# A change to a kernel

A Trainium2 kernel in raw Bass. Each change is traced through the code before it is run; then its result is given, and at the end why.

## The inputs

From the reference program:

~~~python
kernel_name = 'mk_sandwich_d1_jaxref_r8_4e29d8'
~~~

The reference program's inputs, by name, type and shape:

~~~text
L0_attn_x: float32 [16, 512, 128]
L0_attn_ln_w: float32 [4, 128]
L0_attn_ln_b: float32 [4, 128]
L0_attn_log_dt: float32 [4, 128]
L0_attn_A_re_log: float32 [4, 128, 32]
L0_attn_A_im: float32 [4, 128, 32]
L0_attn_C_re: float32 [4, 128, 32]
L0_attn_C_im: float32 [4, 128, 32]
L0_attn_D_skip: float32 [4, 128]
L0_attn_W_out: float32 [4, 256, 128]
L0_attn_b_out: float32 [4, 256]
L0_ffn_w1: float32 [8, 512, 128]
L0_ffn_w2: float32 [8, 128, 256]
L0_ffn_router_w: float32 [8, 128]
~~~

## The kernel

This version passes the check below. Parts that the changes do not touch are left out, as marked.

~~~python
import concourse.bass as bass
from concourse import mybir
from contextlib import ExitStack
P = 128
NL, H, N = 4, 128, 32
B, L = 16, 512
J = L // P
TILES = J * B
CHUNK = 16
CHUNKS = TILES // CHUNK
PART = 8
NORMS = TILES // PART
QUADS = TILES // 4
DVE_TILES = 1
FIRST_DVE_TILES = 2
NORMS_BEFORE = QUADS * (4 - FIRST_DVE_TILES) + (NL - 1) * QUADS * (4 - DVE_TILES)
# ... lines 17 to 29 stand in the diff
XTS = [(2 * P * tiles + E * (XP - 1)) // XP for _, tiles in SEGMENTS]
FIRSTS = [sum(XTS[:g]) for g in range(SEGS)]
EXPERT_TILES = sum(XTS)
MOST_X = max(XTS)
UNROLL = 4
# ... lines 35 to 40 stand in the diff
SLOTS = 12
# ... lines 42 to 49 stand in the diff
KPAD = 128
KROW = KPAD + L
EPS = 1e-5
F32 = mybir.dt.float32
F16 = mybir.dt.float16
# ... lines 55 to 63 left out
Z_SCALE = 1024.0
K_SCALE = 8192.0
W_SCALE = 256.0
I_SCALE = 16.0
# ... lines 68 to 72 left out
class Steps:
    def __init__(self, eng, sem, base=0):
        self.eng, self.sem, self.base, self.n = eng, sem, base, 0
    def done(self, ins):
        ins.then_inc(self.sem, 1)
# ... lines 78 to 125 stand in the diff
    y_sorted = [nc.dram_tensor(f"y_sorted{g}", [XTS[g] * XP, H], F32) for g in range(SEGS)]
    ctx = ExitStack()
    with ctx:
        def sb(name, shape):
            return ctx.enter_context(nc.sbuf_tensor(name, shape, F32))
        def sem(name):
            return ctx.enter_context(nc.semaphore(name))
        psum = ctx.enter_context(nc.psum_tensor("bank", [P, 8, 512], F32))
        bank = [psum[:, i, :] for i in range(8)]
# ... lines 135 to 158 left out
        ident = sb("ident", [P, P])
# ... lines 160 to 179 left out
        def var_part(p):
            return var[:, p % 2 * PART:(p % 2 + 1) * PART]
        def gate_of(q):
            return psum[:, q % 2 * 2:q % 2 * 2 + 2, :].rearrange("p b (t n) -> p (b t) n", t=2)[:, :, H:2 * H]
# ... lines 184 to 190 stand in the diff
            return buf[:, :, :].rearrange("p c t -> p (c t)")[:, quads[0] * 4:(quads[-1] + 1) * 4]
        par = ln_tmp[:, 4:12, :]
        sm = sb("sm", [P, 16, H])
        d_row = glu_work[:].rearrange("p a b n -> p (a b n)").rearrange("p (h b) -> p h b", h=H)
# ... lines 195 to 223 left out
        at = [0]
        def part(n, *dims):
            piece = toep_flat[:, at[0]:at[0] + n]
            at[0] += n
# ... lines 228 to 235 stand in the diff
        w1_row = toep_flat[:, 0:E * WE].bitcast(F16).rearrange("p (k m) -> p k m", k=2)
        w2_row = toep_flat[:, E * WE:E * WE + E * 2 * H].bitcast(F16)
        equal, left = (part(MOST_CHOICE * E).rearrange("p (t e) -> p t e", e=E) for _ in range(2))
        found = part(MOST_CHOICE).rearrange("p (t o) -> p t o", o=1)
        logits = part(TILES * E).rearrange("p (t e) -> p t e", e=E)
# ... lines 241 to 249 stand in the diff
        slot = part(2 * TILES).bitcast(U32).rearrange("p (k t) -> p k t", k=2)
        eps_of = part(TILES)
        slot_f = part(2 * MOST).rearrange("p (k t) -> p k t", k=2)
        hot_of = part(2 * MOST_CHOICE * E).rearrange("p (k t e) -> p k t e", k=2, e=E)
        place = part(MOST * E).rearrange("p (t e) -> p t e", e=E)
        n_tiles, ends, base = (part(E) for _ in range(3))
        past = part(MOST_X * E).rearrange("p (i e) -> p i e", e=E)
        owner_f = part(MOST_X)
        at[0] = -(-at[0] // 4) * 4
        owner_of = part(EXPERT_TILES).bitcast(I32)
        mask = part(MOST_CHOICE * E // 2).bitcast(BF16).rearrange("p (t e) -> p t e", e=E)
        below = part(P // 2).bitcast(BF16)
        all_ones = part(P // 2).bitcast(BF16)
        xT_dense = part(DENSE_PAIRS * XP).bitcast(F16).rearrange("p (s n) -> p s n", s=DENSE_PAIRS)
        dense_sum = part(4 * len(DENSE) * H).rearrange("p (t h) -> p t h", h=H)
        dense_lead, dense_gate = (part(4 * len(DENSE) * E).rearrange("p (t e) -> p t e", e=E) for _ in range(2))
        tile_no = part(MOST_X)
# ... lines 267 to 272 stand in the diff
                return dense_sum[:, at_d:at_d + n, :]
            c, at_c = divmod(t, CHUNK)
            buf, at_t = (z_tok, ybuf)[c // 2], c % 2 * 2 * CHUNK + k * CHUNK + at_c
            return buf[:, at_t:at_t + n, :]
# ... lines 277 to 305 left out
        s_x2, s_z2, s_z2T, s_z2sb = sem("x_reloaded"), sem("z2_ready"), sem("z2T_psum"), sem("z2T_ready")
# ... lines 307 to 309 left out
        s_logits, s_lread, s_mask = sem("logits"), sem("logits_read"), sem("mask_ready")
        s_prefix, s_slots, s_mc = sem("prefix_psum"), sem("slots_ready"), sem("moe_const")
        s_fill = sem("sorted_zeroed")
        s_ew = [sem(f"expert_weights{i}") for i in range(3)]
        s_scat = [sem(f"scattered{g}") for g in range(SEGS)]
        s_gath = [sem(f"gathered{i}") for i in range(len(PIECES))]
        s_xt = [sem(f"x_tile_loaded{k}") for k in range(RING)]
        s_whi, s_wlo = sem("weights_high"), sem("weights_low")
        s_yt = [sem(f"expert_y_stored{k}") for k in range(RING)]
        s_xT, s_xThi, s_xTsb, s_hid, s_silu, s_inner = (sem("xT_psum"), sem("xT_high"), sem("xT_ready"),
                                                        sem("hidden_psum"), sem("silu_done"), sem("inner_ready"))
        s_ihi, s_ilo, s_yps, s_yout = (sem("inner_high"), sem("inner_low"), sem("expert_y_psum"), sem("expert_y_ready"))
        s_dhi, s_dlow, s_dlead, s_dexp, s_acc = (sem("dense_high"), sem("dense_low"), sem("dense_logits_less_top"),
                                                 sem("dense_exp"), sem("dense_sums"))
# ... lines 324 to 334 left out
        def _(sp):
# ... lines 336 to 406 left out
            sp.wait_ge(s_wlo, 1)
            sp.dma_start(stage[2], w2.rearrange("p e c n -> p e (c n)")).then_inc(s_ew[2], 16)
            def rows(buf, n):
                return buf[n * XP:(n + 1) * XP, :].rearrange("(p t) h -> p (t h)", t=2)
            def load(n):
                g = [n >= first for first in FIRSTS].count(True) - 1
                if n == FIRSTS[g]:
                    sp.wait_ge(s_scat[g], 16 * 2 * SEGMENTS[g][1])
                if n >= RING:
                    sp.wait_ge(s_xT, n - RING + 1)
                sp.dma_start(x_tile[:, n % RING].rearrange("p t h -> p (t h)"),
# ... lines 418 to 431 stand in the diff
                sp.dma_start(out[:, tiles, :], hres[:, tiles, :]).then_inc(s_out, 16)
            sp.wait_ge(s_out, 16 * len(PIECES))
        @block.gpsimd
        def _(pool):
            nc.gpsimd.memset(ln_tmp[:, 0:4, :], 0.0).then_inc(s_const, 1)
            nc.gpsimd.iota(iota[:, 0:NB], pattern=[[1, NB]], base=0, channel_multiplier=0,
                           allow_small_or_imprecise_dtypes=True).then_inc(s_iota, 1)
            nc.gpsimd.memset(ident[:, :], 0.0).then_inc(s_sel, 1)
# ... lines 440 to 450 left out
            nc.gpsimd.affine_select(out=ident[:, :], in_=ident[:, :], compare_op=ALU.not_equal, fill=1.0,
                                    base=0, pattern=[[-1, P]], channel_multiplier=1).then_inc(s_sel, 1)
            nc.gpsimd.affine_select(out=d_sel[:, :, 0:1], in_=d_sel[:, :, 0:1], compare_op=ALU.not_equal, fill=1.0,
                                    base=0, pattern=[[-N, NL], [0, 1]], channel_multiplier=1).then_inc(s_sel, 1)
# ... lines 455 to 461 left out
            def moments_of(steps, quads, stats, sums, diff, m2, s_in):
                n = len(quads) * 4
                first = quads[0] % 4 * 4
# ... lines 465 to 502 left out
            nc.gpsimd.affine_select(out=below, in_=all_ones, compare_op=ALU.is_gt, fill=0.0,
                                    base=0, pattern=[[1, P]], channel_multiplier=-1).then_inc(s_mc, 1)
            last_layer = Steps(pool, s_moment, (NL - 1) * MOMENT_STEPS)
            def h_moments(u):
                pool.wait_ge(s_bn, (NL - 1) * TILES + (PAIRS[u][-1] + 1) * 4)
                moments_of(last_layer, PAIRS[u], stats, sums, diff, m2, s_norm_in)
# ... lines 509 to 531 stand in the diff
                if g == 0 and from_dma == 0:
# ... lines 533 to 539 stand in the diff
            def gather(i):
                first, n = PIECES[i]
                g = [first >= start for start, _ in SEGMENTS].count(True) - 1
# ... lines 543 to 552 stand in the diff
            h_moments(0)
            h_moments(1)
            for u in range(2, 6):
                h_moments(u)
                z2_moments(u - 2)
            h_moments(6)
            scatter(0, 0, 4)
            h_moments(7)
# ... lines 561 to 567 stand in the diff
                gather(i)
        @block.scalar
        def _(act):
# ... lines 571 to 575 left out
            A(sm[:, 3, :], sm[:, 1, :], ACT.Tanh, scale=0.5).then_inc(s_exp1, 1)
            for a in range(NA):
                A(p_mag[:, :, a], sm[:, 1, :], ACT.Exp, scale=float(NB * a)).then_inc(s_pmag_done, 1)
            for b in range(NB):
                A(q_mag[:, :, b], sm[:, 1, :], ACT.Exp, scale=float(b)).then_inc(s_qmag_done, 1)
# ... lines 581 to 583 left out
            A(sm[:, 6, :], sm[:, 4, :], ACT.Sin, scale=0.5).then_inc(s_e2, 1)
            A(sm[:, 7, :], sm[:, 4, :], ACT.Abs).then_inc(s_act, 1)
            act.wait_ge(s_pcyc, 2)
            A(p_sin, p_ang, ACT.Sin, scale=-TURN).then_inc(s_ptrig, 1)
            act.wait_ge(s_act, 1)
            A(sm[:, 8, :], sm[:, 7, :], ACT.Sin, bias=half_pi[:, 0:1], scale=-1.0).then_inc(s_e2, 1)
# ... lines 590 to 592 left out
            A(p_cnt, p_ang, ACT.Sin, bias=half_pi[:, 0:1], scale=-TURN).then_inc(s_ptrig, 1)
            act.wait_ge(s_qcyc, 1)
            A(q_im, q_ang, ACT.Sin, scale=TURN).then_inc(s_qtrig, 1)
# ... lines 596 to 598 left out
            A(q_re, q_ang, ACT.Sin, bias=half_pi[:, 0:1], scale=-TURN).then_inc(s_qtrig, 1)
            def block(g):
                act.wait_ge(s_kps, g + 1)
                for layer in range(NL):
                    rows = slice(layer * N, (layer + 1) * N)
                    for k, src in ((0, cp_re), (1, cp_im)):
                        A(cp_blk[rows, g % 2, k, :, layer, :], src[rows, g * 16:(g + 1) * 16, :],
                          ACT.Copy).then_inc(s_blk, 1)
# ... lines 607 to 697 left out
            def high_weights(i):
# ... lines 699 to 701 left out
                A(pair_of[i][:, 0], stage[i], ACT.Copy, scale=W_SCALE).then_inc(s_whi, 1)
            def normalize_h(q):
                act.wait_ge(s_norm_in, CHUNKS + (NL - 1) * len(UNITS) + q // 2 + 1)
# ... lines 705 to 707 left out
                for k in range(4):
                    A(unit_bufs[q % len(unit_bufs)][:, k, :], hres[:, q * 4 + k, :], ACT.Identity,
                      scale=rstd_q[:, k:k + 1], bias=shift_q[:, k:k + 1]).then_inc(s_norm, 1)
            def normalize_z2(q):
# ... lines 712 to 716 left out
                for k in range(4):
                    A(ybuf[:, q * 4 + k, :], hres[:, q * 4 + k, :], ACT.Identity,
                      scale=rstd_q[:, k:k + 1], bias=shift_q[:, k:k + 1]).then_inc(s_z2, 1)
            def z2T_copy(q):
                act.wait_ge(s_z2T, q + 1)
                if q in DENSE:
                    pairs = slice(2 * DENSE.index(q), 2 * DENSE.index(q) + 2)
                    A(xT_dense[:, pairs, 0:XP], bank[4].rearrange("p (s n) -> p s n", s=2), ACT.Copy, scale=2.0 * Z_SCALE).then_inc(s_dhi, 1)
                if q - 2 in DENSE:
                    act.wait_ge(s_dlow, DENSE.index(q - 2) + 1)
                A(z2T[:, q % 2, :], bank[4], ACT.Copy).then_inc(s_z2sb, 1)
            for q in range(QUADS + 10):
# ... lines 729 to 732 left out
                if q in WEIGHT_STEPS:
                    high_weights(WEIGHT_STEPS.index(q))
                if q >= 10:
                    z2T_copy(q - 10)
                if 4 <= q < QUADS + 4:
                    normalize_h(q - 4)
                if 9 <= q < QUADS + 9:
# ... lines 740 to 777 stand in the diff
                act.wait_ge(s_last_in, i + 1)
                for t in range(first, first + n):
                    y1 = y_of(0, t)[:, 0, :]
                    A(y1, y1, ACT.Identity, scale=all_tiles(rstd_of)[:, t:t + 1],
                      bias=all_tiles(shift_of)[:, t:t + 1]).then_inc(s_last, 1)
        @block.tensor
        def _(pe):
            MM = nc.tensor.matmul
            pe.wait_ge(s_same, NL)
            pe.wait_ge(s_bound_in, 1)
            MM(bank[2][:, 0:H], same_layer, sm[:, 0, :], start=True, stop=True).then_inc(s_bound, 1)
            pe.wait_ge(s_pw, 1)
            pe.wait_ge(s_sel, 5)
            nc.tensor.transpose(bank[3][:, 0:P], sm[:, 0, :], ident[:, :]).then_inc(s_pwT, 1)
            pe.sem_inc(s_kps, 2)
            pe.wait_ge(s_dpad, 1)
            pe.wait_ge(s_qready, 2)
            with pe.Fori(0, 4) as g2:
                for s in range(2):
# ... lines 797 to 800 left out
                    for c in range(16):
                        for k, q in ((0, q_re), (1, q_im)):
                            last = MM(bank[s][0:NL * NA, c * NB:(c + 1) * NB],
# ... lines 804 to 806 left out
                    last.then_inc(s_kps, 1)
            pe.wait_ge(s_ones, 1)
            pe.sem_inc(s_conv, GROUPS)
            pe.wait_ge(s_wts, 16 * 2)
            def convolve(layer):
                pe.wait_ge(s_z, (layer + 1) * QUADS)
                for g in range(GROUPS):
# ... lines 814 to 823 left out
                    last.then_inc(s_conv, 1)
# ... lines 825 to 862 left out
            def z2_transpose(q):
# ... lines 864 to 866 left out
                for t in range(4):
                    last = nc.tensor.transpose(bank[4][:, t * P:(t + 1) * P], ybuf[:, q * 4 + t, :], ident[:, :])
                last.then_inc(s_z2T, 1)
            def route(q):
                c = CHOICE_OF[q]
                pe.wait_ge(s_z2sb, q + 1)
                if q * 4 == CHOICES[c][0] and c > 0:
                    pe.wait_ge(s_lread, c)
                for t in range(4):
                    at_t = (q * 4 + t - CHOICES[c][0]) * E
                    last = MM(bank[5][:, at_t:at_t + E], z2T[:, q % 2, t * P:(t + 1) * P], router_sb[:, :],
                              start=True, stop=True)
                if q in LAST_QUADS:
                    last.then_inc(s_logits, 1)
            def count(c):
                pe.wait_ge(s_mc, 6)
                pe.wait_ge(s_mask, c + 1)
                if c > 0:
                    pe.wait_ge(s_slots, c)
                n = SEGMENTS[c][1]
                skip = SEGMENTS[c][0] - CHOICES[c][0]
                ranks = counts_bank(c)[:, 0:n * E]
                MM(ranks, below, mask[:, skip:skip + n].rearrange("p t e -> p (t e)"), start=True, stop=False)
                for t in range(n - 1):
                    MM(ranks[:, (t + 1) * E:].rearrange("p (t e) -> p t e", e=E), all_ones,
                       mask[:, skip + t:skip + t + 1, :].to_broadcast([P, n - 1 - t, E]), start=False, stop=(t == n - 2))
                for t in range(n):
                    last = MM(counts_bank(c)[:, n * E:n * E + E], all_ones, mask[:, skip + t, :],
                              start=(t == 0), stop=(t == n - 1))
                last.then_inc(s_prefix, 1)
            forward(0)
            for q in range(QUADS + 10):
                if q + 1 < QUADS:
                    forward(q + 1)
                if q >= 10:
                    z2_transpose(q - 10)
                if q < QUADS:
# ... lines 904 to 982 stand in the diff
            TT, STT, TS = V.tensor_tensor, V.scalar_tensor_tensor, V.tensor_scalar
            dve.sem_inc(s_ksb, 2)
            dve.sem_inc(s_glu, 2)
            st = Steps(dve, s_dve)
            def turn_off(out, ang, cnt):
                st.done(TS(cnt, ang, 1.0 / TWO_PI, ROUND, ALU.mult, ALU.add))
                st.after()
                st.done(TS(cnt, cnt, ROUND, None, ALU.subtract))
                st.after()
                st.done(STT(out, cnt, -TWO_PI_HI, ang, ALU.mult, ALU.add))
# ... lines 993 to 1019 left out
            def first_moments(i):
# ... lines 1021 to 1023 left out
                moments(st, lambda k: hres[:, c * CHUNK + k, :], mean_of[:, c], i if i > 0 else None,
                        scale=Z_SCALE if which == "h" else 1.0)
            def first_shift(c):
                dve.wait_ge(s_rstd, c + 1)
                STT(shift_of[:, c], mean_of[:, c], -1.0, rstd_of[:, c], ALU.mult, ALU.mult).then_inc(s_h_in, 1)
# ... lines 1029 to 1333 left out
            def choose(c):
                first, n = CHOICES[c]
                tiles = slice(first, first + n)
                def wide(v):
                    return v.to_broadcast([P, n, E])
                if c == 0:
                    dve.wait_ge(s_mc, 6)
                dve.wait_ge(s_logits, c + 1)
                V.tensor_copy(logits[:, tiles, :], bank[5][:, 0:n * E].rearrange("p (t e) -> p t e", e=E)).then_inc(s_lread, 1)
                dve.wait_ge(s_lread, c + 1)
                values = logits[:, tiles, :]
                if c > 0:
                    dve.wait_ge(s_prefix, c)
                equal_c, found_c = equal[:, 0:n], found[:, 0:n]
                for k in range(2):
                    best, hot = top[:, k, tiles].unsqueeze(2), hot_of[:, k, 0:n]
                    st.done(V.tensor_reduce(best, values, AX.X, ALU.max))
                    st.after()
                    st.done(TT(equal_c, values, wide(best), ALU.is_equal))
                    st.after()
                    st.done(TT(equal_c, equal_c, rank.unsqueeze(1).to_broadcast([P, n, E]), ALU.mult))
                    st.after()
                    st.done(V.tensor_reduce(found_c, equal_c, AX.X, ALU.max))
                    st.after()
                    st.done(TT(hot, equal_c, wide(found_c), ALU.is_equal))
                    st.after()
                    if k == 0:
                        st.done(STT(left[:, 0:n], hot, -1e30, values, ALU.mult, ALU.add))
                        st.after()
                        values = left[:, 0:n]
                TT(mask[:, 0:n], hot_of[:, 0, 0:n], hot_of[:, 1, 0:n], ALU.add).then_inc(s_mask, 1)
                for d, q in enumerate(DENSE):
                    if DENSE_CHOICES[d] == c:
                        quad, quad_d = slice(4 * q, 4 * q + 4), slice(4 * d, 4 * d + 4)
                        TT(dense_lead[:, quad_d], logits[:, quad, :],
                           top[:, 0, quad].unsqueeze(2).to_broadcast([P, 4, E]), ALU.subtract).then_inc(s_dlead, 1)
                        dve.wait_ge(s_mask, c + 1)
                        st.done(V.tensor_copy(dense_gate[:, quad_d], mask[:, 4 * q - first:4 * q - first + 4]))
# ... lines 1372 to 1380 left out
            def leads():
                TT(logits, logits, top[:, 0, :].unsqueeze(2).to_broadcast([P, TILES, E]), ALU.subtract).then_inc(s_lead, 1)
                TT(top[:, 1, :], top[:, 1, :], top[:, 0, :], ALU.subtract).then_inc(s_lead, 1)
# ... lines 1384 to 1388 left out
            def places(g):
                (first, tiles), xt = SEGMENTS[g], XTS[g]
                skip = first - CHOICES[g][0]
                hot_g = hot_of[:, :, skip:skip + tiles]
                dve.wait_ge(s_prefix, g + 1)
                count = counts_bank(g)[:, tiles * E:tiles * E + E]
                st.done(TS(n_tiles, count, 1.0 / XP, (XP - 1.0) / XP - 0.5 + 0.5 / XP, ALU.mult, ALU.add))
                st.after()
                st.done(TS(n_tiles, n_tiles, ROUND, None, ALU.add))
                st.after()
                st.done(TS(n_tiles, n_tiles, ROUND, None, ALU.subtract))
                st.after()
                st.done(V.tensor_tensor_scan(ends, ones8, n_tiles, 0.0, ALU.mult, ALU.add))
                st.after()
                st.done(TT(base, ends, n_tiles, ALU.subtract))
                st.done(TT(past[0:1, 0:xt], tile_no[0:1, 0:xt].unsqueeze(2).to_broadcast([1, xt, E]),
                           ends[0:1].unsqueeze(1).to_broadcast([1, xt, E]), ALU.is_ge))
                st.after()
                st.done(TS(base, base, float(XP), None, ALU.mult))
                st.done(V.tensor_reduce(owner_f[0:1, 0:xt].unsqueeze(2), past[0:1, 0:xt], AX.X, ALU.add))
                st.after()
                st.done(TS(owner_of[0:1, FIRSTS[g]:FIRSTS[g] + xt], owner_f[0:1, 0:xt], E - 1.0, float(WE), ALU.min, ALU.mult))
                ranks = counts_bank(g)[:, 0:tiles * E].rearrange("p (t e) -> p t e", e=E)
                st.done(TT(place[:, 0:tiles], ranks, base.unsqueeze(1).to_broadcast([P, tiles, E]), ALU.add))
                st.after()
                for k in range(2):
                    st.done(TT(hot_g[:, k], hot_g[:, k], place[:, 0:tiles], ALU.mult))
                st.after()
                for k in range(2):
                    st.done(V.tensor_reduce(slot_f[:, k, 0:tiles].unsqueeze(2), hot_g[:, k], AX.X, ALU.add))
                st.after()
                V.tensor_copy(slot[:, :, first:first + tiles], slot_f[:, :, 0:tiles]).then_inc(s_slots, 1)
            for q in range(QUADS + 13):
                if 1 <= q <= QUADS:
                    glu(q - 1)
                    residual(q - 1)
                if q - 1 in WEIGHT_STEPS:
                    low_weights(WEIGHT_STEPS.index(q - 1))
                if 5 <= q < QUADS + 5:
# ... lines 1428 to 1478 stand in the diff
                for k in range(n):
                    st.done(V.bn_stats(stats[:, k, :], y_of(0, first + k)[:, 0, :]))
                if i == 0:
                    token_sums()
                st.after()
                st.done(TT(mean_i, stats[:, 0:n, 1], stats[:, 0:n, 4], ALU.add))
                st.done(TT(diff[:, 0:n], stats[:, 0:n, 1], stats[:, 0:n, 4], ALU.subtract))
# ... lines 1486 to 1494 left out
            def last_shift(i):
                first, n = PIECES[i]
# ... lines 1497 to 1500 left out
                STT(shift_i, mean_i, -1.0, rstd_i, ALU.mult, ALU.mult).then_inc(s_last_in, 1)
            def result(i):
                first, n = PIECES[i]
                tiles = slice(first, first + n)
                dve.wait_ge(s_last, sum(count for _, count in PIECES[:i + 1]))
                TT(hres[:, tiles, :], y_of(0, first, n), hres[:, tiles, :], ALU.add).then_inc(s_res, 1)
# ... lines 1507 to 1514 left out
def kernel(**inputs):
# ... lines 1516 to 1528 left out
    for name, a in zip(_NAMES, laid):
        a = np.ascontiguousarray(a)
        arrays[f"in_{name}"] = a
        args.append(nc.dram_tensor(f"in_{name}", a.shape, mybir.dt.from_np(a.dtype), kind="ExternalInput").ap())
    args.append(nc.dram_tensor("out_0", (P, TILES, H), F32, kind="ExternalOutput").ap())
# ... lines 1534 to 1537 left out
~~~

## The check

Each version is built for the chip and then run in the instruction-level simulator with its race detector on. The run must end, and the outputs must be finite and agree with the reference within bounds. A version can fail by a data race, a semaphore race, a deadlock, NaN or inf, wrong values, a read of memory that it has not written, or a refusal by the build. The simulator fills memory that was never written with NaN and refuses most reads of bytes that still belong to an earlier tile.

## Change 1, to the kernel above

~~~diff
--- before.py
+++ after.py
@@ -17,13 +17,13 @@
 PAIRS = [range(q, q + 2) for q in range(0, QUADS, 2)]
 UNITS = [range(q, q + 2) for q in range(0, QUADS - 2, 2)] + [range(QUADS - 2, QUADS - 1), range(QUADS - 1, QUADS)]
 E, I = 8, 256
-CHOICES = ((0, 12), (12, 20), (32, 16), (48, 16))
+CHOICES = ((0, 12), (12, 24), (36, 20), (56, 8))
 LAST_QUADS = [(first + n) // 4 - 1 for first, n in CHOICES]
 CHOICE_OF = [c for c, (_, n) in enumerate(CHOICES) for _ in range(n // 4)]
 MOST_CHOICE = max(n for _, n in CHOICES)
-DENSE = (3,)
+DENSE = (3, 14, 15)
 DENSE_CHOICES = [CHOICE_OF[q] for q in DENSE]
-SEGMENTS = ((0, 12), (16, 16), (32, 16), (48, 16))
+SEGMENTS = ((0, 12), (16, 20), (36, 20))
 SEGS = len(SEGMENTS)
 MOST = max(n for _, n in SEGMENTS)
 XP = 2 * P
@@ -35,6 +35,10 @@
 RING = 4
 DENSE_PAIRS = 2 * len(DENSE)
 DENSE_STEPS = E * DENSE_PAIRS
+CHOOSE_AT, PLACE_AT = [], []
+for _c, _q in enumerate(LAST_QUADS):
+    CHOOSE_AT.append(max([_q + 10] + PLACE_AT[-1:]))
+    PLACE_AT.append(CHOOSE_AT[-1] + 2)
 NA, NB = 16, 32
 GROUP = 4
 GROUPS = H // GROUP
@@ -42,8 +46,8 @@
 TOEP_SLOTS = SLOTS + 3
 WORK_SLOTS = 8
 Z2_BY_DVE = 2
-GATHERED = [(0, 12), (16, 16), (32, 16), (48, 8), (56, 4), (60, 2), (62, 2)]
-PIECES = [(4 * q, 4) for q in DENSE] + GATHERED
+GATHERED = [(0, 12), (16, 16), (32, 4), (36, 12), (48, 8)]
+PIECES = GATHERED + [(4 * q, 4) for q in DENSE]
 assert sum(n for _, n in PIECES) == TILES
 WEIGHT_STEPS = (19, 20, 22)
 SUM_GROUP, TURN_GROUP, BIAS_LAG = 5, 9, 11
@@ -78,48 +82,50 @@
         self.n += 1
     def after(self):
         self.eng.wait_ge(self.sem, self.base + self.n)
-LOOPED = 4
-TURNS = (EXPERT_TILES - 1 - LOOPED) // UNROLL
+EARLY = 4
+LOOPED = 8
+TURNS = (EXPERT_TILES - 6 - LOOPED) // UNROLL + 1
 LAST_STEPS = LOOPED + TURNS * UNROLL
-STEPS = DENSE_STEPS + EXPERT_TILES
-assert DENSE_STEPS % UNROLL == 0 and (EXPERT_TILES - LOOPED) % UNROLL == 0
-DENSE_LOOPED = 2
-LEAD = 1
+STEPS = EXPERT_TILES + DENSE_STEPS
+LATE = 4
+BURSTS = (4, 4, 3, 2)
 class Step:
     def __init__(self, at, turn=None):
         self.at, self.turn = at, turn
     def __add__(self, d):
         return Step(self.at + d, self.turn)
-    def div(self, base, d, per_turn=UNROLL):
-        there = (self.at - base) // d
+    def div(self, d, per_turn=UNROLL):
+        there = self.at // d
         return there if self.turn is None else self.turn * (per_turn // d) + there
-    def n(self, base=0):
-        return self.div(base, 1)
     @property
-    def tile(self):
-        return self.n(DENSE_STEPS)
+    def n(self):
+        return self.div(1)
+    @property
+    def pair(self):
+        return self.div(2)
+    @property
+    def is_sorted(self):
+        return 0 <= self.at < EXPERT_TILES
     @property
     def dense(self):
-        return 0 <= self.at < DENSE_STEPS
+        return EXPERT_TILES <= self.at < STEPS
     @property
-    def is_sorted(self):
-        return DENSE_STEPS <= self.at < STEPS
-def tile_steps(eng, step, dense_loop):
-    n = 0
-    if dense_loop:
-        for n in range(DENSE_LOOPED):
-            step(Step(n))
-        with eng.Fori(0, DENSE_STEPS // UNROLL - 1) as i:
-            for n in range(DENSE_LOOPED, DENSE_LOOPED + UNROLL):
-                step(Step(n, i))
-        n = DENSE_LOOPED + DENSE_STEPS - UNROLL
-    for n in range(n, DENSE_STEPS + LOOPED):
-        step(Step(n))
+    def dense_at(self):
+        quad, rest = divmod(self.at - EXPERT_TILES, 2 * E)
+        return rest // 2, 2 * quad + rest % 2
+    @property
+    def is_step(self):
+        return 0 <= self.at < STEPS
+def two(s, is_one):
+    return [s + d for d in range(2) if is_one(s + d)]
+def cycles(eng, cycle):
+    for s in range(-EARLY, LOOPED, 2):
+        cycle(Step(s))
     with eng.Fori(0, TURNS) as i:
-        for n in range(DENSE_STEPS + LOOPED, DENSE_STEPS + LOOPED + UNROLL):
-            step(Step(n, i))
-    for n in range(DENSE_STEPS + LAST_STEPS, STEPS + 2):
-        step(Step(n))
+        for s in range(LOOPED, LOOPED + UNROLL, 2):
+            cycle(Step(s, i))
+    for s in range(LAST_STEPS, STEPS + LATE, 2):
+        cycle(Step(s))
 def build(nc, x, a_re_log, a_im, c_re, c_im, log_dt, d_skip, ln_w, ln_b, w_out, b_rows, w1, w2, router, out):
     kd = nc.dram_tensor("kernels_dram", [NL, H, KROW, 2], F16)
     z_sorted = [nc.dram_tensor(f"z_sorted{g}", [(XTS[g] + XTS[g] % 2) * XP, H], F32) for g in range(SEGS)]
@@ -184,7 +190,7 @@
         def value_of(q):
             return psum[:, q % 2 * 2:q % 2 * 2 + 2, :].rearrange("p b (t n) -> p (b t) n", t=2)[:, :, 0:H]
         def counts_bank(c):
-            return bank[6 + c % 2] if c < CHUNKS - 1 else bank[1]
+            return bank[6 + c % 2]
         def all_tiles(buf):
             return buf[:, :, :].rearrange("p c t -> p (c t)")
         def tiles_of(buf, quads):
@@ -228,8 +234,9 @@
             return piece
         w1_16 = part(E * 2 * I).bitcast(F16).rearrange("p (k e n) -> p k e n", k=2, e=E)
         w2_16 = part(E * 2 * H).bitcast(F16).rearrange("p (e k n) -> p k e n", k=2, e=E)
+        tiles_in_out = part(E // 2 * 2 * I)
         stage = [sm[:, :, :].rearrange("p a h -> p (a h)").rearrange("p (e n) -> p e n", e=E // 2),
-                 part(E // 2 * 2 * I).rearrange("p (e n) -> p e n", e=E // 2),
+                 tiles_in_out.rearrange("p (e n) -> p e n", e=E // 2),
                  sm[:, :, :].rearrange("p a h -> p (a h)").rearrange("p (e n) -> p e n", e=E)]
         pair_of = [w1_16[:, :, 0:E // 2], w1_16[:, :, E // 2:E], w2_16]
         WE = 2 * I
@@ -241,9 +248,9 @@
         top = part(2 * TILES).rearrange("p (k t) -> p k t", k=2)
         total = part(TILES)
         z2T = part(1024).rearrange("p (s n) -> p s n", s=2)
-        x_tile = part(RING * 2 * H).rearrange("p (s t h) -> p s t h", s=RING, t=2)
-        xT = part(2 * XP).bitcast(F16).rearrange("p (s n) -> p s n", s=2)
-        y_tile = part(RING * 2 * H).rearrange("p (s n) -> p s n", s=RING)
+        x_tile = tiles_in_out[:, 0:RING * 2 * H].rearrange("p (s t h) -> p s t h", s=RING, t=2)
+        y_tile = tiles_in_out[:, RING * 2 * H:2 * RING * 2 * H].rearrange("p (s n) -> p s n", s=RING)
+        xT = part(RING * XP).bitcast(F16).rearrange("p (s n) -> p s n", s=RING)
         tile_work = glu_work[:].rearrange("p a b n -> p (a b n)").rearrange("p (s n) -> p s n", n=I // P * XP)
         gate_act, inner = tile_work[:, 0:2], tile_work[:, 2:4]
         inner16 = tile_work[:, 4:8].bitcast(F16).rearrange("p s (k n) -> p s k n", k=2)
@@ -267,6 +274,8 @@
         ones8 = part(E)
         rank = part(E)
         assert at[0] <= WORK_SLOTS * GROUP * L, at[0]
+        def y_psum(s):
+            return bank[6 + s.at % 2][:, s.at // 2 % 2 * 2 * H:(s.at // 2 % 2 + 1) * 2 * H]
         def y_of(k, t, n=1):
             if t // 4 in DENSE:
                 at_d = DENSE.index(t // 4) * 4 + t % 4
@@ -418,14 +427,17 @@
                              rows(z_sorted[g], n - FIRSTS[g])).then_inc(s_xt[n % RING], 16)
             def store(n):
                 g = [n >= first for first in FIRSTS].count(True) - 1
-                sp.wait_ge(s_yout, n + 1)
+                sp.wait_ge(s_yout, n // 2 + 1)
                 sp.dma_start(rows(y_sorted[g], n - FIRSTS[g]), y_tile[:, n % RING, :]).then_inc(s_yt[n % RING], 16)
-            LAG = 3
-            for n in range(EXPERT_TILES + RING + LAG):
-                if n < EXPERT_TILES:
-                    load(n)
-                if n >= RING + LAG:
-                    store(n - RING - LAG)
+            sp.wait_ge(s_wlo, 2)
+            LAG = 12
+            for n in range(0, EXPERT_TILES + LAG + 1, 2):
+                for tile in (n, n + 1):
+                    if tile < EXPERT_TILES:
+                        load(tile)
+                for tile in (n - LAG, n - LAG + 1):
+                    if 0 <= tile < EXPERT_TILES:
+                        store(tile)
             for i, (first, n) in enumerate(PIECES):
                 tiles = slice(first, first + n)
                 sp.wait_ge(s_res, i + 1)
@@ -509,23 +521,13 @@
             def z2_moments(u):
                 pool.wait_ge(s_bn2, (PAIRS[u][-1] + 1) * 4)
                 moments_of(last_layer, PAIRS[u], z2_stats, z2_sums, z2_diff, z2_m2, s_z2_in)
-            transfers = [0]
-            def in_step(stored=None):
-                d = transfers[0]
-                transfers[0] += 1
-                if d < 36:
-                    if d % 3 == 0:
-                        pool.wait_ge(s_z2T, min(6 + d // 3, QUADS))
-                    return
-                if stored is None:
-                    step, second = (d - 36) // 2 - LEAD, d % 2
-                else:
-                    step, second = stored
-                if 0 < step < STEPS:
-                    if second == 0:
-                        pool.wait_ge(s_hid, step)
-                    else:
-                        pool.wait_ge(s_yps, step - 1)
+            transfers, burst, left = [0], [0], [0]
+            def in_burst(size, most):
+                if left[0] == 0:
+                    burst[0] += 1
+                    pool.wait_ge(s_hid, min(2 * burst[0], most))
+                    left[0] = size
+                left[0] -= 1
             def scatter(g, from_dma=0, to_dma=None):
                 first, n = SEGMENTS[g]
                 pool.wait_ge(s_slots, g + 1)
@@ -533,7 +535,11 @@
                     pool.wait_ge(s_fill, 16 * SEGS)
                 for i in range(from_dma, 2 * n if to_dma is None else to_dma):
                     k, t = i // n, first + i % n
-                    in_step()
+                    if transfers[0] >= 36:
+                        in_burst(BURSTS[0] if g == 1 else BURSTS[1], (FIRSTS[g] - 6) // 2 * 2 + 2)
+                    elif transfers[0] % 3 == 0:
+                        pool.wait_ge(s_z2T, min(6 + transfers[0] // 3, QUADS))
+                    transfers[0] += 1
                     nc.gpsimd.indirect_dma_start(
                         out=z_sorted[g][:, :], out_offset=bass.IndirectOffsetOnAxis(ap=slot[:, k, t:t + 1], axis=0),
                         in_=ybuf[:, t, :], in_offset=None).then_inc(s_scat[g], 16)
@@ -543,10 +549,10 @@
                 if first == SEGMENTS[g][0]:
                     for m in range(RING):
                         pool.wait_ge(s_yt[m], 16 * len(range(m, FIRSTS[g] + XTS[g], RING)))
+                    burst[0] = max(burst[0], (FIRSTS[g] + XTS[g]) // 2 + 3)
                 for k in range(2):
                     for t in range(first, first + n):
-                        i_g = 2 * (first - SEGMENTS[g][0]) + k * n + t - first
-                        in_step((DENSE_STEPS + FIRSTS[g] + XTS[g] + 2 + i_g // 2, i_g % 2) if 0 < g < SEGS - 1 else None)
+                        in_burst(BURSTS[3] if g == SEGS - 1 else BURSTS[2], STEPS)
                         nc.gpsimd.indirect_dma_start(
                             out=y_of(k, t)[:, 0, :], out_offset=None, in_=y_sorted[g][:, :],
                             in_offset=bass.IndirectOffsetOnAxis(ap=slot[:, k, t:t + 1], axis=0)).then_inc(s_gath[i], 16)
@@ -561,7 +567,7 @@
             scatter(0, 4)
             for g in range(1, SEGS):
                 scatter(g)
-            for i in range(len(DENSE), len(PIECES)):
+            for i in range(len(GATHERED)):
                 if PIECES[i][0] == SEGMENTS[-1][0]:
                     for g, (_, n) in enumerate(SEGMENTS):
                         pool.wait_ge(s_scat[g], 16 * 2 * n)
@@ -740,38 +746,49 @@
                     normalize_z2(q - 9)
             act.wait_ge(s_dlead, len(DENSE))
             A(dense_lead, dense_lead, ACT.Exp, scale=2.0).then_inc(s_dexp, 1)
-            def xT_high(n, at):
-                act.wait_ge(s_xT, n + 1)
-                if at >= 2:
-                    act.wait_ge(s_hid, n + DENSE_STEPS - 1)
-                A(xT[:, at % 2, 0:XP], bank[at % 2][:, 0:XP], ACT.Copy, scale=2.0 * Z_SCALE).then_inc(s_xThi, 1)
-            def step(s):
-                k = s.at % 4
-                if s.at < STEPS:
-                    act.wait_ge(s_hid, s.n() + 1)
-                    A(gate_act[:, k % 2, :], bank[2 + k % 2 * 2][:, :], ACT.Silu,
-                      scale=1.0 / (Z_SCALE * W_SCALE)).then_inc(s_silu, 1)
-                done = s + -2
-                if done.is_sorted:
-                    m = done.at % RING
-                    act.wait_ge(s_yps, done.n() + 1)
-                    if s.turn is not None or done.at >= DENSE_STEPS + RING:
-                        act.wait_ge(s_yt[m], done.div(DENSE_STEPS, RING) * 16)
-                    A(y_tile[:, m, :], bank[6 + m % 2][:, 0:2 * H], ACT.Copy,
-                      scale=1.0 / (I_SCALE * W_SCALE)).then_inc(s_yout, 1)
-                ahead = s + 2
-                if ahead.is_sorted:
-                    xT_high(ahead.tile, ahead.at - DENSE_STEPS)
-                if s.at < STEPS:
-                    if s.dense and s.at >= 4:
-                        act.wait_ge(s_yps, s.n() - 3)
-                    act.wait_ge(s_inner, s.n() + 1)
-                    A(inner16[:, k, 0, :], inner[:, k % 2, :], ACT.Copy,
-                      scale=I_SCALE / (Z_SCALE * W_SCALE)).then_inc(s_ihi, 1)
-            tile_steps(act, step, False)
             act.wait_ge(s_lead, 2)
             A(logits, logits, ACT.Exp, scale=2.0).then_inc(s_lexp, 1)
             A(top[:, 1, :], top[:, 1, :], ACT.Exp, scale=2.0).then_inc(s_lexp, 1)
+            def silu(s):
+                act.wait_ge(s_hid, s.n + 1)
+                A(gate_act[:, s.at % 2, :], bank[2 + s.at % 2 * 2][:, :], ACT.Silu,
+                  scale=1.0 / (Z_SCALE * W_SCALE)).then_inc(s_silu, 1)
+            def inner_high(s):
+                act.wait_ge(s_inner, s.n + 1)
+                A(inner16[:, s.at % 4, 0, :], inner[:, s.at % 2, :], ACT.Copy,
+                  scale=I_SCALE / (Z_SCALE * W_SCALE)).then_inc(s_ihi, 1)
+            def xT_high(tiles):
+                first, n = tiles[0], len(tiles)
+                m = first.at % RING
+                if first.at >= RING:
+                    act.wait_ge(s_hid, (first + (n - RING)).n)
+                act.wait_ge(s_xT, (first + n).n)
+                A(xT[:, m:m + n, 0:XP], bank[m // 2].rearrange("p (s n) -> p s n", s=2)[:, 0:n], ACT.Copy,
+                  scale=2.0 * Z_SCALE).then_inc(s_xThi, 1)
+            def y_out(tiles):
+                first, n = tiles[0], len(tiles)
+                m, half = first.at % RING, first.at // 2 % 2
+                if first.at >= RING:
+                    for j in range(n):
+                        act.wait_ge(s_yt[m + j], first.div(RING) * 16)
+                A(y_tile[:, m:m + n, :], psum[:, 6:6 + n, half * 2 * H:(half + 1) * 2 * H], ACT.Copy,
+                  scale=1.0 / (I_SCALE * W_SCALE)).then_inc(s_yout, 1)
+            def cycle(s):
+                steps = two(s, lambda t: t.is_step)
+                for t in steps:
+                    silu(t)
+                ahead = two(s + EARLY, lambda t: t.is_sorted)
+                if ahead:
+                    xT_high(ahead)
+                if steps and s.at >= LATE:
+                    act.wait_ge(s_yps, (s + (len(steps) - LATE)).n)
+                for t in steps:
+                    inner_high(t)
+                done = two(s + -LATE, lambda t: t.is_sorted)
+                if done:
+                    act.wait_ge(s_yps, (done[-1] + 1).n)
+                    y_out(done)
+            cycles(act, cycle)
             for i, (first, n) in enumerate(PIECES):
                 act.wait_ge(s_var, 2 * CHUNKS + i + 1)
                 A(all_tiles(rstd_of)[:, first:first + n], var[:, 0:n], ACT.Sqrt).then_inc(s_root, 1)
@@ -904,79 +921,76 @@
                     weights(q)
                 if 10 <= q:
                     route(q - 10)
-                    for c in range(SEGS - 1):
-                        if q == max(LAST_QUADS[c] + 11, 14):
+                    for c in range(SEGS):
+                        if q == max(CHOOSE_AT[c] + 1, 14):
                             count(c)
             pe.wait_ge(s_wlo, 3)
             pe.wait_ge(s_dlow, len(DENSE))
-            pe.wait_ge(s_lread, CHUNKS)
+            pe.wait_ge(s_lread, len(CHOICES))
             pe.wait_ge(s_z2sb, QUADS)
-            pe.wait_ge(s_slots, SEGS - 1)
+            pe.wait_ge(s_slots, SEGS)
             PARTS = ((0, 0), (0, 1), (1, 0))
             def transpose_in(s):
-                k = s.at % RING
-                if s.at == DENSE_STEPS + 1:
-                    pe.wait_ge(s_slots, SEGS)
-                pe.wait_ge(s_xt[k], (s.div(DENSE_STEPS, RING) + 1) * 16)
+                m = s.at % RING
+                pe.wait_ge(s_xt[m], (s.div(RING) + 1) * 16)
                 for t in range(2):
-                    last = nc.tensor.transpose(bank[k % 2][:, t * P:(t + 1) * P], x_tile[:, k, t, :], ident[:, :])
+                    at_t = (m % 2 * 2 + t) * P
+                    last = nc.tensor.transpose(bank[m // 2][:, at_t:at_t + P], x_tile[:, m, t, :], ident[:, :])
                 last.then_inc(s_xT, 1)
             experts = {}
             def owners(s, behind, ahead):
                 _, values = nc.values_load_multi_w_load_instructions(
-                    owner_of[0:1, bass.ds(s.tile - behind, behind + ahead)], engines=(mybir.EngineType.PE,), min_val=0,
+                    owner_of[0:1, bass.ds((s + -behind).n, behind + ahead)], engines=(mybir.EngineType.PE,), min_val=0,
                     max_val=(E - 1) * WE, skip_runtime_bounds_check_because="the owner is the minimum with E - 1, times WE")
                 for j in range(behind + ahead):
                     experts[s.at - behind + j] = values[j]
             def expert_of(s):
-                return s.div(0, DENSE_PAIRS) * WE if s.dense else experts[s.at]
-            def step(s):
-                k = s.at % 4
-                if (s + 1).is_sorted:
-                    transpose_in(s + 1)
-                if s.at < STEPS:
-                    at_tile = s.at - DENSE_STEPS
-                    if at_tile == 0:
-                        owners(s, 0, LOOPED)
-                    elif at_tile == LOOPED:
-                        owners(s, LOOPED, UNROLL)
-                    elif at_tile == LAST_STEPS:
-                        owners(s, LOOPED, EXPERT_TILES - LAST_STEPS)
-                    e = expert_of(s)
-                    if s.dense:
-                        xT_s = xT_dense[:, s.at % DENSE_PAIRS]
-                    else:
-                        xT_s = xT[:, k % 2]
-                        pe.wait_ge(s_xTsb, s.tile + 1)
-                    if s.at >= 2:
-                        pe.wait_ge(s_inner, s.n() - 1)
-                    for piece in range(2 * I // P):
-                        out = bank[2 + k % 2 * 2 + piece // 2]
-                        for i, (pw, px) in enumerate(PARTS):
-                            last = MM(out[:, piece % 2 * XP:(piece % 2 + 1) * XP],
-                                      w1_row[:, pw, bass.ds(e + piece * P, P)],
-                                      xT_s[:, px * XP:(px + 1) * XP], start=(i == 0), stop=(i == 2))
-                    last.then_inc(s_hid, 1)
-                done = s + -2
-                if done.at >= 0:
-                    m = done.at % 4
-                    e = expert_of(done)
-                    pe.wait_ge(s_ilo, done.n() + 1)
-                    if done.at < DENSE_STEPS + 2:
-                        pe.wait_ge(s_acc, done.n() + 3)
-                    else:
-                        pe.wait_ge(s_yout, done.tile - 1)
-                    for t in range(2):
-                        for piece in range(I // P):
-                            for i, (px, pw) in enumerate(PARTS):
-                                at_tok = piece * XP + t * P
-                                last = MM(bank[6 + m % 2][:, t * H:(t + 1) * H], inner16[:, m, px, at_tok:at_tok + P],
-                                          w2_row[:, bass.ds(e + (pw * 2 + piece) * H, H)],
-                                          start=(piece == 0 and i == 0), stop=(piece == 1 and i == 2))
-                    last.then_inc(s_yps, 1)
-                if s.at == 1:
-                    count(CHUNKS - 1)
-            tile_steps(pe, step, True)
+                return experts[s.at] if s.is_sorted else s.dense_at[0] * WE
+            def weights_at(s, at, n):
+                e = expert_of(s)
+                return slice(e + at, e + at + n) if s.dense else bass.ds(e + at, n)
+            def first_product(s):
+                xT_s = xT[:, s.at % RING] if s.is_sorted else xT_dense[:, s.dense_at[1]]
+                if s.at >= 2:
+                    pe.wait_ge(s_inner, (s + -1).n)
+                for piece in range(2 * I // P):
+                    out = bank[2 + s.at % 2 * 2 + piece // 2]
+                    for i, (pw, px) in enumerate(PARTS):
+                        last = MM(out[:, piece % 2 * XP:(piece % 2 + 1) * XP],
+                                  w1_row[:, pw, weights_at(s, piece * P, P)],
+                                  xT_s[:, px * XP:(px + 1) * XP], start=(i == 0), stop=(i == 2))
+                last.then_inc(s_hid, 1)
+            def second_product(s):
+                pe.wait_ge(s_ilo, (s + 1).n)
+                before = s + -4
+                if before.is_sorted:
+                    pe.wait_ge(s_yout, before.pair + 1)
+                elif before.dense:
+                    pe.wait_ge(s_acc, before.at - EXPERT_TILES + 1)
+                for t in range(2):
+                    for piece in range(I // P):
+                        for i, (px, pw) in enumerate(PARTS):
+                            at_tok = piece * XP + t * P
+                            last = MM(y_psum(s)[:, t * H:(t + 1) * H], inner16[:, s.at % 4, px, at_tok:at_tok + P],
+                                      w2_row[:, weights_at(s, (pw * 2 + piece) * H, H)],
+                                      start=(piece == 0 and i == 0), stop=(piece == 1 and i == 2))
+                last.then_inc(s_yps, 1)
+            def cycle(s):
+                if s.at in (0, 4):
+                    owners(s, 0, 4)
+                elif s.at == LOOPED:
+                    owners(s, LATE, UNROLL)
+                elif s.at == LAST_STEPS:
+                    owners(s, LATE, EXPERT_TILES - LAST_STEPS)
+                if s.is_sorted:
+                    pe.wait_ge(s_xTsb, s.pair + 1)
+                for t in two(s + EARLY, lambda t: t.is_sorted):
+                    transpose_in(t)
+                for t in two(s + -LATE, lambda t: t.is_step):
+                    second_product(t)
+                for t in two(s, lambda t: t.is_step):
+                    first_product(t)
+            cycles(pe, cycle)
         @block.vector
         def _(dve):
             V = nc.vector
@@ -1428,51 +1442,58 @@
                     add_x(q - 5)
                     if q - 5 in range(Z2_BY_DVE * 4 + 3, QUADS, 4):
                         z2_moments((q - 5) // 4)
-                if q - 10 in LAST_QUADS:
-                    choose(LAST_QUADS.index(q - 10))
-                if q - 12 in LAST_QUADS[:-1]:
-                    places(LAST_QUADS.index(q - 12))
+                if q in PLACE_AT[:SEGS]:
+                    places(PLACE_AT.index(q))
+                if q in CHOOSE_AT:
+                    choose(CHOOSE_AT.index(q))
                 if q - 11 in DENSE:
                     dense_low(DENSE.index(q - 11))
             gates()
-            dve.sem_inc(s_acc, 4)
-            def xT_low(n, k):
-                dve.wait_ge(s_xThi, n + 1)
-                STT(xT[:, k % 2, XP:2 * XP], bank[k % 2][:, 0:XP], 2.0 * Z_SCALE, xT[:, k % 2, 0:XP], ALU.mult, ALU.subtract).then_inc(s_xTsb, 1)
+            leads()
+            def gated(s):
+                dve.wait_ge(s_silu, s.n + 1)
+                if s.at >= 2:
+                    dve.wait_ge(s_ilo, (s + -1).n)
+                TT(inner[:, s.at % 2, :], bank[3 + s.at % 2 * 2][:, :], gate_act[:, s.at % 2, :], ALU.mult).then_inc(s_inner, 1)
+            def inner_low(s):
+                dve.wait_ge(s_ihi, s.n + 1)
+                STT(inner16[:, s.at % 4, 1, :], inner[:, s.at % 2, :], I_SCALE / (Z_SCALE * W_SCALE),
+                    inner16[:, s.at % 4, 0, :], ALU.mult, ALU.subtract).then_inc(s_ilo, 1)
+            def xT_low(tiles):
+                first, n = tiles[0], len(tiles)
+                m = first.at % RING
+                dve.wait_ge(s_xThi, first.pair + 1)
+                STT(xT[:, m:m + n, XP:2 * XP], bank[m // 2].rearrange("p (s n) -> p s n", s=2)[:, 0:n], 2.0 * Z_SCALE,
+                    xT[:, m:m + n, 0:XP], ALU.mult, ALU.subtract).then_inc(s_xTsb, 1)
             def accumulate(s):
-                e, pair = s.at // DENSE_PAIRS, s.at % DENSE_PAIRS
+                (e, pair), d = s.dense_at, s.at - EXPERT_TILES
                 dve.wait_ge(s_yps, s.at + 1)
                 if e > 0:
-                    dve.wait_ge(s_acc, 4 + s.at - DENSE_PAIRS + 1)
+                    dve.wait_ge(s_acc, d - 1)
                 for t in range(2):
                     tile = dense_sum[:, 2 * pair + t, :]
-                    last = STT(tile, bank[6 + s.at % 2][:, t * H:(t + 1) * H], dense_gate[:, 2 * pair + t, e:e + 1], tile, ALU.mult, ALU.add)
+                    last = STT(tile, y_psum(s)[:, t * H:(t + 1) * H], dense_gate[:, 2 * pair + t, e:e + 1], tile, ALU.mult, ALU.add)
                 last.then_inc(s_acc, 1)
-            def step(s):
-                k = s.at % 4
-                if (s + 1).is_sorted:
-                    xT_low((s + 1).tile, k + 1)
-                if (s + -3).dense:
-                    accumulate(s + -3)
-                if 1 <= s.at < STEPS + 1:
-                    dve.wait_ge(s_ihi, s.n())
-                    STT(inner16[:, (k - 1) % 4, 1, :], inner[:, (k - 1) % 2, :], I_SCALE / (Z_SCALE * W_SCALE),
-                        inner16[:, (k - 1) % 4, 0, :], ALU.mult, ALU.subtract).then_inc(s_ilo, 1)
-                if s.at < STEPS:
-                    dve.wait_ge(s_silu, s.n() + 1)
-                    if s.at >= 2:
-                        dve.wait_ge(s_ilo, s.n() - 1)
-                    TT(inner[:, k % 2, :], bank[3 + k % 2 * 2][:, :], gate_act[:, k % 2, :], ALU.mult).then_inc(s_inner, 1)
-                if s.at == DENSE_STEPS - 2:
-                    places(SEGS - 1)
-                    leads()
-            tile_steps(dve, step, False)
+            def cycle(s):
+                steps = two(s, lambda t: t.is_step)
+                for t in steps:
+                    gated(t)
+                ahead = two(s + EARLY, lambda t: t.is_sorted)
+                if ahead:
+                    xT_low(ahead)
+                for t in steps:
+                    inner_low(t)
+                for t in two(s + -LATE, lambda t: t.dense):
+                    accumulate(t)
+            cycles(dve, cycle)
             def weighted_sum(i):
                 first, n = PIECES[i]
                 mean_i = all_tiles(mean_of)[:, first:first + n]
-                if i >= len(DENSE):
+                if i < len(GATHERED):
                     dve.wait_ge(s_gath[i], 16 * 2 * n)
-                for t in range(first, first + n) if i >= len(DENSE) else ():
+                else:
+                    dve.wait_ge(s_acc, (i - len(GATHERED) + 1) * 2 * E)
+                for t in range(first, first + n) if i < len(GATHERED) else ():
                     y1, y2 = (y_of(k, t)[:, 0, :] for k in range(2))
                     st.done(STT(y1, y2, top[:, 1, t:t + 1], y1, ALU.mult, ALU.add))
                 st.after()
~~~

### Trace

1. Hunks in order.
- Constants: `CHOICES`, `DENSE = (3, 14, 15)`, three `SEGMENTS`.
- `CHOOSE_AT`, `PLACE_AT`: loop steps for choose and places.
- `PIECES`: gathered first, dense last.
- `Step`, `cycles`: two steps a cycle, sorted before dense.
- `counts_bank`: banks 6, 7.
- `tiles_in_out`: `stage[1]` aliased with `x_tile`, `y_tile`; `xT` four slots.
- `y_psum`: halves of banks 6, 7.
- SP: `s_wlo`, `LAG = 12`, `s_yout`.
- Pool: `in_burst` on `s_hid`; gather range.
- ACT, PE, DVE cycles: banks 0 to 7, `s_xT`, `s_xThi`, `s_xTsb`, `s_hid`, `s_inner`, `s_ihi`, `s_ilo`, `s_yps`, `s_yout`, `s_acc`.
- `weighted_sum`: `s_gath`, `s_acc`.

2. Numbers. XTS: (3072+2040)//256 = 19, (5120+2040)//256 = 27, 27. FIRSTS = 0, 19, 46; EXPERT_TILES = 73. DENSE_STEPS = 48, STEPS = 121. TURNS = 59//4+1 = 15, LAST_STEPS = 68. LAST_QUADS = 2, 8, 13, 15. CHOOSE_AT = 12, 18, 23, 25; PLACE_AT = 14, 20, 25, 27. Count bank: 20·8+8 = 168 columns; logits 24·8 = 192; both fit.

3. Choose, count, places. DVE: choose at q = 12, 18, 23, 25; places at 14, 20, 25, with places(2) before choose(3), so `hot_of` is read first. PE counts at 14, 19, 24. route(3) at PE q = 13 needs `s_lread` 1, given in choose(0). route(14) at q = 24 needs `s_lread` 3 from choose(2), which needs route(13) and `s_prefix` 2; both come earlier. choose(3) needs `s_prefix` 3, from count(2). No cycle. Quads 14, 15: `q - 2 in DENSE` only concerns quad 5; `dense_low` at q = 25, 26 lies inside range(29). Its body and `gates` are left out.

4. Does the `stage[1]` alias collide? SP waits `s_wlo` 2 before any load. `y_tile` writes follow PE's `s_wlo` 3. Size 2048 = 1024 + 1024. Closed by those waits. Space: 2048 words freed, 512 + 1024 + 1024 and small pieces added.

5. Banks 0/1 and `xT`. Cycle s transposes tiles s+4, s+5 into `bank[m // 2]`, last holding tiles s, s+1 (pair s/2). PE waits `s_xTsb` ≥ s.pair+1: xT_low of that pair, after xT_high, is done. Cycles −4, −2 write banks 0, 1 fresh. xT_high(s+4) waits `s_hid` ≥ s+4+2−4 = s+2, so first products of s, s+1 have read those slots. For tile 72 (n = 1): `s_hid` ≥ 69, `s_xT` ≥ 73. Cycle 68 transposes tile 72 alone, so 73 ends all writes to bank 0. Cycle 72 waits `s_xTsb` 37, the 37th increment.

6. Intra-cycle deadlock? ACT cycle s: silu s, s+1, xT_high, then `s_yps` ≥ s−2, inner_high. PE issues second products s−4, s−3 before the first products, giving s−2. second_product(s−4) needs `s_ilo` s−3 from DVE's cycle s−4, and `s_yout` pair(s−8)+1 from ACT's cycle s−4. All earlier.

7. Banks 6/7 in the sorted phase. `y_psum(s)` is bank 6 + s%2, half s//2%2. ACT's y_out(s−4, s−3) in cycle s reads `psum[:, 6:8, half]`. PE's cycle s+2 writes second products of s−2, s−1 into the other half of the same banks, and its printed wait is `s_yout` for pair (s−6)/2 only. The Trainium skill, PSUM — Partial Sum Buffer, states that different columns of one bank still collide, so another order is needed. Does one exist? second_product(s−2) waits `s_ilo` ≥ s−1, from cycle s−2. The cycle head waits `s_xTsb` ≥ (s+2)/2+1, pair of tiles s+2, s+3, produced in DVE's cycle s−2. `transpose_in(s+6)` waits `s_xt`; the load waits `s_xT` ≥ s+3, and stores of tiles 12 behind. None depends on y_out of ACT's cycle s, which is the last thing in that cycle, after inner_high(s+1).

8. Concrete trip. ACT cycle 4: y_out(0, 1) reads banks 6, 7 columns 0:256. PE cycle 6: second_product(2) writes bank 6 columns 256:512; `before = −2` is neither sorted nor dense, so only `s_ilo` ≥ 3. PE enters cycle 6 directly after first_product(5), while ACT still runs silu(5), xT_high, inner_high, y_out. The reverse order is also absent: y_out waits `s_yps` ≥ 2 only, the earlier wait being `s + (2 − 4)` = 2, and silu waits `s_hid` 6, all cycle 4. `s_inner` comes from DVE, which waits only ACT and `s_ilo`. So TensorE's write and ScalarE's read of bank 6 are unordered in both directions, on all 128 partitions, at disjoint columns. The `start=True` there clears bits, not data, so values in the other half survive; the fault is the bank conflict. The old code had `s_yout` ≥ done.tile − 1, which covered the previous user of that bank; the new wait covers only the same half.

9. Same pattern in the dense phase. accumulate(s−4) on DVE reads one half; second_product(s−2) writes the same bank and waits `s_acc` only for step s−6. Unordered again. accumulate's own wait `s_acc` ≥ d−1 covers step d−2, the same pair; DVE's removed `sem_inc(s_acc, 4)` matches the new counts. At the boundary, y_out(72) on ACT reads bank 6 and accumulate(73) bank 7. Steps 73, 74 have e = 0 for pairs 0, 1.

10. SP against Pool. load(19) comes at n = 18 and needs scatter 1. Transfers 24 to 35 are free, the other 28 form 7 bursts waiting `s_hid` up to min(14, 14). Cycle 12 (hid 14) transposes 16, 17, already loaded. ACT's y_out in cycle 10 (tiles 6, 7) waits `s_yt` for stores 2, 3, issued at n = 14; stores 4, 5 at n = 16. First product 12 needs `s_inner` 11, gated(10), silu(10) after y_out(4, 5), which needs stores 0, 1. First product 13 needs gated(11). Second products 8, 9 need y_out(4, 5). Reached. Scatter 2: 10 bursts up to 34, cap 42, load(46) at n = 46; reachable. Does the LAG loop lock? load(n) waits `s_xT` n−3; store(n−12) needs y_out in cycle n−8, which needs store(n−16), issued earlier. The range ends at n = 84, storing 72.

11. Gathers. Group 0 waits stores up to 18; burst = 12, waits from 26. Group 1 from 54, group 2 from 80 in bursts of 2: 20 bursts reach 118 ≤ 121. `y_of` writes into `ybuf` rows: chunk 2 maps to ybuf 0:32, chunk 3 to 32:64; these start at piece (32, 4), while the wait on all `s_scat` sits at piece (36). Pool ran scatter 2 earlier, but issue is not completion. Piece (32, 4) writes ybuf 0:4 and 16:20, sources of scatters 0 and 1, complete through the stores awaited for group 1. Closed.

12. Owners. Loop: tiles s−4 to s+3; tail: 64 to 72, nine values. `owner_of` is written before `s_slots` 3. Loop waits: y_out `first.div(RING)` at 4 gives (i+1)·16, at 6 likewise; correct for tiles 4+4i, 6+4i. `leads()` now overwrites `logits` after choose(3); the lines after `dense_lead` are left out.

13. Weighing. No deadlock or count error appears. The unordered pair is second_product(2) writing bank 6 against y_out(0, 1) reading it, repeated in every cycle; no semaphore chain orders them on any schedule. The forecast is a data race by PSUM bank conflict. A pass remains only if the detector counts disjoint columns as separate or needs overlap in time.

Verdict before the run: it fails with a data race (chance of passing: 42 in 100).

### Result

The version failed with a data race.

~~~text
PsumBankConflict: PSUM bank conflict (core 0): Activation READ(bank) and the earlier PE WRITE(bank) both use PSUM bank 6, partitions 0-31, and nothing orders them: the earlier instruction is PE instruction #5382 and engine Activation is only synchronized with PE instructions through #5366.
Prior Instruction I-7758 :  PE Matmult out=[dt.float32@bank_set+3456:[[4096, 128], [1, 128]]] in=[dt.float16@toep_set:R[PE_tmp_7742][[49152, 128], [1, 128]], dt.float16@glu_work_set+7040:[[8192, 128], [1, 128]]] start_tensor_calc=False stop_tensor_calc=True tile_size=(128, 128) tile_position=(0, 0)  update:S[expert_y_psum]++1
Current Instruction I-3216 : ACT Activation wait:S[expert_y_psum]>=2 out=[dt.float32@toep_set+7168:[[24576, 128], [1, 512]]] in=[dt.float32@bank_set+3072:[[4096, 128], [512, 2], [1, 256]], 0, 0.000244140625, 0] func=ActivationFunctionType.Copy  update:S[expert_y_ready]++1
~~~

## Trying a fix

Step 8 found it: I-7758, the last matmul of `second_product(2)`, writes bank 6 at +3456 while I-3216, `y_out` of tiles 0 and 1, reads from +3072. `before = s + -4` guards a half, so waits must cover the bank's previous user, `s + -2`; that mends step 9's dense case too.

~~~diff
--- before.py
+++ after.py
@@ -963,5 +963,5 @@
             def second_product(s):
                 pe.wait_ge(s_ilo, (s + 1).n)
-                before = s + -4
+                before = s + -2
                 if before.is_sorted:
                     pe.wait_ge(s_yout, before.pair + 1)
~~~

`second_product(s)` now waits for the `y_out` or `accumulate` of step s - 2, the last reader of its bank, in both phases and at steps 73 to 75. That reader's cycle s + 2 needs only PE's cycle s + 2, and PE waits in cycle s + 4, so no cycle forms. Scatter 1 still reaches `s_hid` 14, since `y_out` of tiles 6 and 7 needs stores issued before load 19. A fault in later phases or left-out lines may still show. Chance of passing: 73 in 100.

The patched version passed the check.

The pass confirms that waiting on step s - 2 orders every conflict the detector sees, though the patched version was not run on a chip. It cures the fault, dense phase included. "needs only PE's cycle s + 2" is false: `y_out` also waits on `s_yt`, set by SP's stores. Given up is the overlap the halves were meant to allow: the next pair's second products can no longer fill one half while the other is read.

## Why change 1 failed

The deciding rule is from the Trainium skill, PSUM — Partial Sum Buffer: two engines on one bank and quadrant collide even at disjoint columns, the run ends with an error and readers mostly get wrong data. A chip would be harmed whenever the accesses overlap (not run). The old kernel was protected by `pe.wait_ge(s_yout, done.tile - 1)`, covering the bank's previous user.

The trace in hindsight. Steps 7 and 8 decided it. The result settles step 13's doubt: the detector treats disjoint columns of one bank as a conflict, on ordering alone. Step 9's dense-phase conflict was not reported; the patched version removes it through the same line, since `s_acc` is now awaited for step s - 2.

Step 11's burst counts are false: the scatters leave `burst[0]` at 7 + 10 = 17, so `max(burst[0], 12)` keeps 17 and group 0 waits `s_hid` from 36, not 26. Group 1's 40 transfers in bursts of 3 end at burst 40 with two transfers left over, so group 2 waits from 82 to 118 in 19 bursts, not from 80 in 20. Step 7's "stores of tiles 12 behind" is off: loads precede stores in each turn, so load(s+6) follows the stores of tiles s-8 and s-7. Step 10's transfers 24 to 35 are free only of `s_hid`; every third waits `s_z2T`. None of these bears on the conflict. Steps 3 and 12 touched left-out lines; step 4 formed no space total.

To carry over. When a change packs several steps' matmul outputs into column halves of one PSUM bank, check that each TensorE write is ordered after the earlier reads of that bank in the same 32-partition quadrants, not only those of the same half, and that each read is ordered after the earlier writes there.
